# A change to a kernel

A Trainium2 kernel in raw Bass. Each change is traced through the code before it is run; then its result is given, and at the end why.

## The inputs

From the reference program:

~~~python
kernel_name = 'mk_gnn_resnorm_d2_gnn_r8_8b49ae'
~~~

The reference program's inputs, by name, type and shape:

~~~text
x: float32 [12500, 64]
src: int32 [400000]
dst: int32 [400000]
edge_attr_32: float32 [400000, 32]
L0_gnn_W1n: float32 [64, 128]
L0_gnn_b1n: float32 [128]
L0_gnn_W2n: float32 [128, 64]
L0_gnn_b2n: float32 [64]
L0_gnn_W1e: float32 [32, 64]
L0_gnn_b1e: float32 [64]
L0_gnn_W2e: float32 [64, 64]
L0_gnn_b2e: float32 [64]
L0_gnn_res_w: float32 [1]
L0_gnn_dp_scale: float32 [1]
L0_gnn_gamma: float32 [64]
L0_gnn_beta: float32 [64]
L1_gnn_W: float32 [64, 64]
L1_gnn_b: float32 [64]
~~~

## The kernel

This version passes the check below. Parts that the changes do not touch are left out, as marked.

~~~python
import concourse.bass as bass
from concourse import mybir
from contextlib import ExitStack
def gnn_two_layers(nc, x, src, dst, src_t, dst_t, edge_attr, W1n, b1n, W2n, b2n, W1e, b1e, W2e, b2e,
                   res_w, dp_scale, gamma, beta, W, b, out):
    f32, i32, bf16, u8 = mybir.dt.float32, mybir.dt.int32, mybir.dt.bfloat16, mybir.dt.uint8
    ALU, ACT, AX = mybir.AluOpType, mybir.ActivationFunctionType, mybir.AxisListType
    P = 128
    N, D = x.shape
    E, DE = src.shape[0], W1e.shape[0]
    HN = W1n.shape[1]
    EPS = 1e-5
    SLOPE = 0.1
    K = 25
    GE = K * P
    G = E // GE
    assert G * GE == E and HN == P and D == 64 and DE == 32
    B = -(-N // P)
# ... lines 19 to 22 left out
    Q = 4
    S = -(-K // Q)
    W_OF = [min(Q, K - Q * s) for s in range(S)]
    BIAS = 2 * S
    BP = B
    NP = B // 2
    T = E // P
    assert B % 2 == 0 and NP % 2 == 1 and T == G * K and B * P <= 1 << 14
    assert S == 7 and G % 2 == 1 and B < 128
    RB = -(-(N + T) // (4 * P)) * 4
    PITCH = 1 << 14
    COLS = B * P
    IG = 7
    BG = B // IG
# ... lines 37 to 43 stand in the diff
    with ctx:
        def sb(name, shape, dt=f32):
            return ctx.enter_context(nc.sbuf_tensor(name, shape, dt))
        def sem(name):
            return ctx.enter_context(nc.semaphore(name))
        node_rows = nc.dram_tensor("node_rows", [BP * P, D], f32).ap()
        counts = nc.dram_tensor("counts", [RB * P, PITCH], u8).ap()
        hop_parts = nc.dram_tensor("hop_parts", [BP * P, 3 * D], bf16).ap()
        digits = nc.dram_tensor("digits", [12, E], bf16).ap()
        row_ends = nc.dram_tensor("row_ends", [G * P, 1], f32).ap()
        range_dram = nc.dram_tensor("range_dram", [1, P], i32).ap()
        X = sb("X", [P, BP, D])
        PARTS_W = 2 * K * 3 * PW // 2
        TAB_W = (B + 1) * (D + 1)
        WORK_W = 2 * K * D + 2 * S * P
        ROWS_W = 2 * K * D
        arena = sb("arena", [P, TAB_W + WORK_W + ROWS_W + T])
        tab = arena[:, 0:TAB_W]
        work = arena[:, TAB_W:TAB_W + WORK_W]
# ... lines 63 to 65 left out
        HP_W = RB * 3 * D // 2
# ... lines 67 to 70 left out
        raw = arena[:, HP_W + 2 * RAW_W:HP_W + 3 * RAW_W].bitcast(u8)\
            .rearrange("p (a b n) -> p a b n", a=RING, n=P)
        U = sb("U", [P, BP, D])
        H_all = sb("H", [P, B + 1, D])
        H = H_all[:, 0:B, :]
        cell = sb("cell", [P, T], i32)
        msg = work[:, 0:2 * K * D].rearrange("p (q k f) -> p q k f", q=2, k=K)
        ea = work[:, 2 * K * D:WORK_W].rearrange("p (q s e) -> p q s e", q=2, s=S)
        eaT = sb("eaT", [P, 4, P])
        hidden_v = sb("hidden_v", [P, 16 * P])
        hb = hidden_v[:, 0:8 * P].rearrange("p (a e) -> p a e", a=4)
# ... lines 82 to 100 stand in the diff
        block0 = sb("block0", [P, B + 1])
        node_id = sb("node_id", [P, BP])
        ident = sb("ident", [P, P])
        upper_f = sb("upper_f", [P, P])
        ones_b = sb("ones_b", [P, P], bf16)
        zeros_b = sb("zeros_b", [1, 512], bf16)
        ones_ff = sb("ones_ff", [P, P])
        ones_f = ones_ff[0:1, :]
# ... lines 109 to 115 stand in the diff
        tile_of = sb("tile_of", [P, K])
        w1n = sb("w1n", [P, 2, P])
        w2n = sb("w2n", [P, D])
# ... lines 119 to 138 left out
        rng_i = sb("rng_i", [P, 2], i32)
        row0 = sb("row0", [P, 1])
        seg_f = sb("seg_f", [P, NS])
        seg_i = sb("seg_i", [1, 2, NS], i32)
        seg_w = sb("seg_w", [1, 2, NS])
        end_i = sb("end_i", [P, K], i32)
        end_f = sb("end_f", [P, K])
        node_of_row = sb("node_of_row", [P, RB], i32)
        added = sb("added", [P, 2, 2, D])
        dst_g = OH[:, :, :].rearrange("p k e -> p (k e)").bitcast(i32)
        parts_2 = H_all[:, :, :].rearrange("p b f -> p (b f)")[:, 0:PARTS_W].bitcast(bf16)\
            .rearrange("p (q k t f) -> p q k t f", q=2, k=K, t=3)
        src_g = arena[:, TAB_W + WORK_W:TAB_W + WORK_W + GE].bitcast(i32)
        row_t = tab[:, 0:T].bitcast(i32)
        tile_no = tab[:, GE:GE + T].bitcast(i32)
        whole = work[:, 0:GE].bitcast(i32)
# ... lines 155 to 164 stand in the diff
        s_turn = {k: sem(f"{k}_turns") for k in ("sync", "gpsimd", "vector", "scalar")}
        s_fill = sem("fills_landed")
        s_const = sem("constants_made")
# ... lines 168 to 180 left out
        s_nb = sem("node_bias_done")
        s_nl = sem("node_leaky_done")
        s_n2 = sem("node_layer2_done")
        s_nc = sem("node_rows_copied")
        s_nst = sem("node_rows_stored")
        s_ea = [sem(f"edge_features_in{q}") for q in range(2)]
        s_idx = [sem(f"src_indices_in{q}") for q in range(2)]
# ... lines 188 to 190 left out
        s_lk = sem("edge_leaky_done")
        s_l2 = sem("edge_layer2_done")
        s_b3 = sem("edge_bias_parts_made")
        s_msg = sem("messages_made")
# ... lines 195 to 199 left out
        s_digit = sem("digits_made")
        s_digst = [sem(f"digits_stored{a}") for a in range(3)]
        s_endi = sem("row_ends_made")
        s_endst = sem("row_ends_marked")
        s_endld = sem("row_ends_loaded")
        s_endtot = sem("row_ends_summed")
        s_rowno = sem("nodes_of_rows_made")
        s_before = sem("tiles_before_rows_counted")
        s_segc = sem("groups_of_segments_counted")
        s_segs = sem("waits_of_segments_made")
        s_f = sem("digits_of_group_in")
        s_zt = sem("zero_tile_made")
# ... lines 212 to 221 stand in the diff
        s_parts = sem("hop_parts_made")
        s_hin = [sem(f"hop_rows_in{h}") for h in range(2)]
        s_a = [sem(f"counts_in{a}") for a in range(RING)]
        s_conv = [sem(f"counts_converted{a}") for a in range(RING)]
# ... lines 226 to 229 left out
        s_rows = [[sem(f"rows_gathered{q}_{s}") for s in range(S)] for q in range(2)]
# ... lines 231 to 251 left out
        s_marks = [sem(f"visit_marks{s}") for s in range(S)]
        s_used = [sem(f"visit_marks_used{s}") for s in range(S)]
# ... lines 254 to 256 left out
        def step(g, s):
            return g * S + s
        def through(n):
            return n + (1 + BIAS)
# ... lines 261 to 274 left out
        def over(e, count, body, apart=0):
            for i in range(apart):
                body(i, 2 * i, 0)
                body(i, 2 * i + 1, 1)
            with e.Fori(apart, count // 2) as i:
                body(i, i * 2, 0)
                body(i, i * 2 + 1, 1)
            if count % 2:
                body(count // 2, count - 1, 0)
        def over_groups(e, body, apart=0):
            over(e, G, body, apart)
        def group_before(i, g, q):
            return None if isinstance(g, int) and g == 0 else (g - 1, 1 - q)
        def pair_through(j):
            return j + 3
# ... lines 290 to 317 left out
        def mark_and_add(e, regs, g, q, which, ids, table, width):
            seen, last_blk, last_row = regs
            lo, hi = block_range(e, g, which)
            with e.Fori(lo, hi + 1, 2) as blk:
                n = e.snap(seen)
                blk = a_block(blk)
                e.wait_ge(s_marks[S - 1], n + 1)
# ... lines 325 to 338 left out
        def add_last(e, n, last_blk, last_row, table, width):
            first = e.snap(last_blk, min_val=0, max_val=B - 1) * width
            row = sums[:, bass.ds(e.snap(last_row, min_val=0, max_val=1), 1), 0:2 * width]
            e.wait_ge(s_used[S - 1], n + 1)
# ... lines 343 to 346 left out
        def sum_by_node(e, v, regs, g, q, which, parts, width):
# ... lines 348 to 350 left out
            with e.Fori(lo, hi + 1, 2):
# ... lines 352 to 355 left out
                for s in range(S):
                    e.wait_ge(s_marks[s], n + 2)
                    for k in range(Q * s, Q * s + W_OF[s]):
                        for half in range(2):
                            for t in range(3):
                                w = width if t == 0 else D
                                mm = nc.tensor.matmul(sums[:, q, half * width:half * width + w],
                                                      OH[:, k, half * P:(half + 1) * P],
                                                      parts[:, k, t, 0:w], start=False, stop=False)
                    if s == S - 1:
                        mm = nc.tensor.matmul(sums[:, q, 0:2 * width], ones_b[0:1, :],
                                              zeros_b[:, 0:2 * width], start=False, stop=True)
                    mm.then_inc(s_used[s], 1)
# ... lines 369 to 375 left out
        def open_sums(e, regs, width):
            for s in range(S - 1):
                e.sem_inc(s_used[s], 1)
            nc.tensor.matmul(sums[:, 1, 0:2 * width], ones_b[0:1, :], zeros_b[:, 0:2 * width],
                             start=True, stop=True).then_inc(s_used[S - 1], 1)
# ... lines 381 to 389 left out
        def row_of(v, n):
            return v.rearrange("(a n) -> a n", a=1) if n is None else \
                v.rearrange("(a n) -> a n", a=1).to_broadcast([n, v.shape[0]])
        @block.sync
        def _(e):
            e.dma_start(dst_g[0:G, :], dst.rearrange("(g e) -> g e", e=GE)).then_inc(s_dg, 16)
            e.dma_start(src_g[0:G, :], src.rearrange("(g e) -> g e", e=GE)).then_inc(s_gsrc, 16)
            e.dma_start(end_i[0:G, :], dst_t[P - 1:P, :].rearrange("a (g k) -> (a g) k", k=K)).then_inc(s_ends, 16)
            e.dma_start(cell[:, :], src_t).then_inc(s_turned, 16)
            e.dma_start(row_t, dst_t).then_inc(s_turned, 16)
            e.wait_ge(s_wzero, 1)
            e.dma_start(dst_i, dst.rearrange("(g p k) -> p g k", p=P, k=K)).then_inc(s_ids, 16)
            e.dma_start(row_ends.rearrange("(p n) a -> p (n a)", p=P), wT[:, :, :].rearrange("p a f -> p (a f)")
                        [:, 0:G]).then_inc(s_mark0, 16)
            e.wait_ge(s_rngd, 1)
            e.dma_start(range_dram[0:1, 0:G].rearrange("a g -> g a"), rng_i[0:G, 0:1])\
# ... lines 406 to 418 stand in the diff
                if isinstance(j, int) and j == NP - 1:
                    e.dma_start(slot[:, 0, :], x[(B - 2) * P:(B - 1) * P, :]).then_inc(s_xr[q], 16)
                    e.dma_start(slot[0:NL, 1, :], x[(B - 1) * P:N, :]).then_inc(s_xr[q], 16)
# ... lines 422 to 433 stand in the diff
                e.dma_start(ea[:, q, :, :].rearrange("p s e -> p (s e)"), edge_attr[bass.ds(g * P, P), :])\
                    .then_inc(s_ea[q], 16)
                e.wait_ge(s_gram, through(step(g - 1, S - 1)))
                e.sem_inc(s_turn["sync"], 1)
                e.dma_start(left[2:8, :], digits[6:12, bass.ds(first, GE)]).then_inc(s_f, 16)
                e.dma_start(right[0:6, :], digits[0:6, bass.ds(first, GE)]).then_inc(s_f, 16)
                e.wait_ge(s_msg, through(step(g - 2, S - 1)))
# ... lines 441 to 450 stand in the diff
            e.dma_start(X[0:NL, B - 1, :], x[(B - 1) * P:N, :]).then_inc(s_xld, 16)
            def load_counts(h, seg, ig):
                r0, r1 = SEGS[h][seg]
                n0 = loads_before(h, seg, ig)
                with e.Fori(0, (r1 - r0) // RING) as n:
                    for a in range(RING):
                        e.wait_ge(s_conv[a], n + (n0 + 1))
                        e.dma_start(raw[:, a, :, :].rearrange("p b n -> p (b n)"),
                                    counts[bass.ds((n * RING + (r0 + a)) * P, P),
                                           ig * BG * P:(ig + 1) * BG * P]).then_inc(s_a[a], 16)
            e.wait_ge(s_segs, 1)
            for h in range(2):
                for seg in range(len(SEGS[h])):
                    if h == 0:
                        for q in range(2):
                            if seg < NS:
                                e.wait_ge(s_put[q], e.value_load(seg_i[0:1, q, seg:seg + 1], min_val=1,
                                                                 max_val=16 * K * ((G + 1) // 2)))
                                e.sem_inc(s_turn["sync"], 1)
                            else:
                                e.wait_ge(s_put[q], 16 * K * ((G + 1 - q) // 2))
# ... lines 472 to 477 left out
            e.wait_ge(s_out, 32)
        @block.gpsimd
        def _(e):
# ... lines 481 to 487 stand in the diff
            e.iota(iota_2[:, :], [[1, 2 * P]], base=0, **small)
            e.iota(block0[:, :], [[P, B + 1]], base=0, **small)
# ... lines 490 to 502 stand in the diff
            e.wait_ge(s_endi, 1)
            for k in range(K):
# ... lines 505 to 531 stand in the diff
                    e.indirect_dma_start(
# ... lines 533 to 545 stand in the diff
            e.wait_ge(s_wzero, 1)
            loads = [(w1n[0:D, 0, :], W1n), (w1n[D:P, 1, :], W1n), (w2n[:, :], W2n),
                     (b1n_c[:, :], b1n.rearrange("(n a) -> n a", a=1)), (b2n_r[:, :], row_of(b2n, None)),
                     (w2e[0:D, 0, :], W2e), (w2e[D:P, 1, :], W2e), (b2e_f[:, :], row_of(b2e, 3)),
# ... lines 550 to 556 left out
            assert len(loads) == N_LOADS
            for to, of in loads:
                e.dma_start(to, of).then_inc(s_load, 16)
            e.sem_inc(s_xTs, 2)
            e.sem_inc(s_nb, 2)
            e.wait_ge(s_load, 16 * N_LOADS)
            def node_copies(i, j, q):
                e.wait_ge(s_xT, pair_through(j))
                e.wait_ge(s_n1, pair_through(j - 2))
                nc.scalar.activation(eaT[:, q, :], bank[0][:, q * P:(q + 1) * P],
                                     ACT.Copy).then_inc(s_xTs, 1)
                e.wait_ge(s_n1, pair_through(j))
                e.wait_ge(s_nl, pair_through(j - 2))
                nc.scalar.activation(hb[:, q, :], bank[1 + q][:, 0:2 * P], ACT.Identity,
                                     bias=b1n_c[:, :]).then_inc(s_nb, 1)
            over(e, NP, node_copies)
            e.sem_inc(s_eb, BIAS)
            e.sem_inc(s_same, BIAS)
            for a in (1, 3):
                e.sem_inc(s_conv[a], 1)
            def mark_same(g, q, s):
                w = W_OF[s]
                e.wait_ge(s_gram, through(step(g, s)))
                if s == 0:
                    e.wait_ge(s_eq, g + 1)
                nc.scalar.activation(same[q][:, tiles(s), :],
                                     bank[5][:, 0:w * P].rearrange("p (k e) -> p k e", e=P),
                                     ACT.Relu, bias=one, scale=-1.0).then_inc(s_same, 1)
            def add_bias(g, s):
                parts, cols = (P, 2 * P) if W_OF[s] == Q else (D, P)
                e.wait_ge(s_l1, through(step(g, s)))
                e.wait_ge(s_lk, through(before4(g, s)))
# ... lines 589 to 592 left out
            def high_of_step(g, q, s):
                e.wait_ge(s_msg, through(step(g, s)))
                make_high(e, v2, g, q, msg[:, q, tiles(s), 0:D], parts_2[:, q, tiles(s), 0, 0:D],
                          signal=(s == S - 1))
            e.sem_inc(v2.high, 2)
            e.sem_inc(v2.low, 2)
# ... lines 599 to 618 left out
            def convert_counts(h, seg, ig):
                r0, r1 = SEGS[h][seg]
                n0 = loads_before(h, seg, ig)
                with e.Fori(0, (r1 - r0) // RING) as n:
                    for a in (1, 3):
                        e.wait_ge(s_a[a], (n + (n0 + 1)) * 16)
                        e.wait_ge(s_afree[a], n + (n0 + 1))
                        nc.scalar.activation(ring[:, a, :, :], raw[:, a, :, :], ACT.Copy).then_inc(s_conv[a], 1)
# ... lines 627 to 636 left out
            for h in range(2):
                last = nc.scalar.activation(wT[h * D:(h + 1) * D, h, :], bank[3][h * D:(h + 1) * D, 0:D],
                                            ACT.Copy)
            last.then_inc(s_wTs, 1)
            e.sem_inc(s_hTs, 2)
            def h2_copies(i, j, q):
                e.wait_ge(s_hT, pair_through(j))
                e.wait_ge(s_lin, pair_through(j - 2))
                nc.scalar.activation(eaT[:, q, :], bank[0][:, q * P:(q + 1) * P],
                                     ACT.Copy).then_inc(s_hTs, 1)
            over(e, NP, h2_copies)
            deviation(3)
        @block.tensor
        def _(e):
            regs = [e.alloc_register(f"pe_{name}") for name in ("seen", "free")]
            e.reg_mov(regs[0], 0)
            for s_of, n in ((s_xT, 2), (s_n1, 2), (s_n2, 2), (s_l1, BIAS), (s_l2, BIAS),
                            (s_gram, BIAS), (v2.done, 2), (s_hT, 2), (s_lin, 2),
                            *((f, 1) for f in s_afree)):
# ... lines 656 to 667 stand in the diff
                nc.tensor.transpose(bank[0][:, q * P:(q + 1) * P],
                                    ea[:, q, 0, :], ident[:, :]).then_inc(s_xT, 1)
                e.wait_ge(s_xTs, pair_through(j))
                e.wait_ge(s_nb, pair_through(j - 2))
                for h in range(2):
                    mm = nc.tensor.matmul(bank[1 + q][:, h * P:(h + 1) * P], w1n[:, h, :],
                                          eaT[:, q, :], start=True, stop=True)
                mm.then_inc(s_n1, 1)
                e.wait_ge(s_nl, pair_through(j))
                e.wait_ge(s_nc, pair_through(j - 2))
                for h in range(2):
                    o = bank[3 + q][:, h * D:(h + 1) * D]
                    nc.tensor.matmul(o, ones_f[:, :], b2n_r[:, :], start=True, stop=False)
# ... lines 681 to 707 stand in the diff
                if W_OF[s] == Q:
                    for h in range(2):
                        mm = nc.tensor.matmul(o[:, h * P:(h + 1) * P], w1e[:, h, :], ea[:, q, s, :],
                                              start=True, stop=True)
                else:
                    mm = nc.tensor.matmul(o[0:D, 0:P], w1e[0:DE, 0, 0:D], ea[0:DE, q, s, :],
                                          start=True, stop=True)
                mm.then_inc(s_l1, 1)
            def layer2(g, s):
                w = W_OF[s]
                e.wait_ge(s_lk, through(step(g, s)))
                e.wait_ge(s_msg, through(before(g, s)))
                o = edge_out(s)
                nc.tensor.matmul(o[:, 0:w * D], ones_b[0:3, :],
                                 b2e_3[:, :].unsqueeze(1).to_broadcast([3, w, D]), start=True, stop=False)
                if w == Q:
                    for h in range(2):
                        mm = nc.tensor.matmul(o[:, h * P:(h + 1) * P], hl[:, s % 4, h * P:(h + 1) * P],
                                              w2e[:, :, :].rearrange("p t f -> p (t f)"),
                                              start=False, stop=(h == 1))
                else:
                    mm = nc.tensor.matmul(o[:, 0:D], hl[0:D, s % 4, 0:P], w2e[0:D, 0, :],
                                          start=False, stop=True)
                mm.then_inc(s_l2, 1)
# ... lines 732 to 735 left out
            def edge_network(i, g, q):
                for s in range(S):
                    if (t := ahead(g, q, s + 2)) is not None:
                        if t[2] == 0:
                            e.wait_ge(s_ea[1 - q], (i + 1 + q) * 16)
                        layer1(*t)
                    layer2(g, s)
                    compare_edges(g, s)
# ... lines 744 to 754 stand in the diff
                before_it = len(hop_bank) * rounds_before(h, seg, ig)
                for j, o in enumerate(hop_bank):
                    if before_it:
                        e.wait_ge(s_taken, before_it - len(hop_bank) + j + 1)
                    nc.tensor.matmul(o[:, 0:6 * D], ones_b[0:1, :], zeros_b[:, 0:6 * D], start=True, stop=False)
                with e.Fori(0, (r1 - r0) // RING) as n:
                    for a in range(RING):
                        e.wait_ge(s_conv[a], n + (n0 + 2))
                        moving = hop_in[:, bass.ds(n * RING + (r0 + a), 1), :].rearrange("p a f -> p (a f)")
                        for b in range(BG):
                            o = hop_bank[b // 2][:, b % 2 * 3 * D:(b % 2 + 1) * 3 * D]
                            mm = nc.tensor.matmul(o, ring[:, a, b, :], moving, start=False, stop=False)
                        mm.then_inc(s_afree[a], 1)
                for o in hop_bank:
                    nc.tensor.matmul(o[:, 0:6 * D], ones_b[0:1, :], zeros_b[:, 0:6 * D], start=False, stop=True)\
                        .then_inc(s_bank, 1)
            for h in range(2):
                e.wait_ge(s_hin[h], 16 * RB)
# ... lines 773 to 776 left out
            nc.tensor.transpose(bank[3][:, 0:D], w_sb[:, :, :].rearrange("p a f -> p (a f)"),
                                ident[0:D, 0:D]).then_inc(s_wT, 1)
            e.wait_ge(s_wTs, 1)
            def last_product(i, j, q):
                e.wait_ge(s_h2, pair_through(j))
                e.wait_ge(s_hTs, pair_through(j - 2))
                nc.tensor.transpose(bank[0][:, q * P:(q + 1) * P],
                                    hb[:, q, 0:P], ident[:, :]).then_inc(s_hT, 1)
                e.wait_ge(s_hTs, pair_through(j))
                e.wait_ge(s_res, pair_through(j - 2))
                for h in range(2):
                    o = bank[1 + q][:, h * D:(h + 1) * D]
                    nc.tensor.matmul(o, ones_f[:, :], b_r[:, :], start=True, stop=False)
                    mm = nc.tensor.matmul(o, eaT[:, q, :], wT[:, h, :],
                                          start=False, stop=True)
                mm.then_inc(s_lin, 1)
            over(e, NP, last_product)
        @block.vector
        def _(e):
            done = [0]
            def link(ins):
                done[0] += 1
                ins.then_inc(s_dv, 1)
                e.wait_ge(s_dv, done[0])
            regs = [e.alloc_register(f"dve_{name}") for name in ("seen", "blk", "row")]
            e.reg_mov(regs[0], 0)
            first_row(e, regs)
            def pack_ranges(low_high):
                link(nc.vector.scalar_tensor_tensor(
# ... lines 806 to 816 stand in the diff
            nc.vector.memset(wT[:, :, :], 0.0)
            nc.vector.memset(ea[:, :, 0, :], 0.0).then_inc(s_wzero, 1)
            e.wait_ge(s_dg, 16)
            link(nc.vector.tensor_reduce(rng_f[0:G, 0:1], dst_g[0:G, :], AX.X, ALU.min))
            link(nc.vector.tensor_reduce(rng_f[0:G, 1:2], dst_g[0:G, :], AX.X, ALU.max))
# ... lines 822 to 827 left out
            link(nc.vector.tensor_tensor(end_f[0:G, :], end_f[0:G, :], tile_of[0:G, :], ALU.add))
            nc.vector.tensor_copy(end_i[0:G, :], end_f[0:G, :]).then_inc(s_endi, 1)
            link(nc.vector.tensor_copy(row0[0:G, :], dst_g[0:G, 0:1]))
# ... lines 831 to 841 stand in the diff
                n = made[0]
                if n >= 3:
                    e.wait_ge(s_digst[n % 3], 16 * stores_to(n % 3, n))
                op(digit[n % 3][0:G, :]).then_inc(s_digit, 1)
                made[0] += 1
                e.wait_ge(s_digit, made[0])
            link(nc.vector.memset(norms[0:G, :], 0.0))
            for ids in (src_g, dst_g):
                for shift in (True, False):
# ... lines 851 to 855 left out
                    x_now = digit[(made[0] - 1) % 3][0:G, :]
                    keep_digit(lambda o: nc.vector.tensor_scalar(o, x_now, -2.0, None, ALU.mult))
                    twice = digit[(made[0] - 1) % 3][0:G, :]
# ... lines 859 to 868 left out
            e.wait_ge(s_endld, 16)
            nc.vector.tensor_reduce(ended[0:RB, :], ends, AX.X, ALU.add).then_inc(s_endtot, 1)
            link(nc.vector.tensor_copy(ends_2[:, 0, :], ends))
            for n in range(7):
                d, now, to = 1 << n, n % 2, 1 - n % 2
                link(nc.vector.tensor_copy(ends_2[:, to, 0:d], ends_2[:, now, 0:d]))
                link(nc.vector.tensor_tensor(ends_2[:, to, d:], ends_2[:, now, d:], ends_2[:, now, 0:P - d], ALU.add))
            link(nc.vector.tensor_tensor(ends_2[:, 0, :], ends_2[:, 1, :], ends, ALU.subtract))
            e.wait_ge(s_before, 1)
            link(nc.vector.tensor_copy(ended_before[0:RB, :], bank[4][0:RB, 0:1]))
            link(nc.vector.tensor_scalar(ends_2[:, 0, :], ends_2[:, 0, :], ended_before[0:RB, :], None, ALU.add))
            link(nc.vector.tensor_tensor(ends_2[:, 0, :], row_no[0:RB, :], ends_2[:, 0, :], ALU.subtract))
            nc.vector.tensor_scalar(ends_2[:, 0, :], ends_2[:, 0, :], 0.0, float(B * P - 1), ALU.max, ALU.min)\
                .then_inc(s_rowno, 1)
            e.wait_ge(s_before, 2)
            link(nc.vector.tensor_copy(node_of_row[:, :], bank[4][:, P:P + RB]))
            link(nc.vector.tensor_copy(seg_w[:, 1, :], bank[5][0:1, 0:NS]))
            link(nc.vector.tensor_scalar(seg_w[:, 0, :], seg_w[:, 1, :], 1.0, None, ALU.add))
            link(nc.vector.tensor_copy(seg_i[:, :, :], seg_w[:, :, :]))
            link(nc.vector.tensor_scalar(seg_i[:, :, :], seg_i[:, :, :], 1, None, ALU.arith_shift_right))
# ... lines 889 to 911 stand in the diff
                link(nc.vector.tensor_tensor(b2e_f[:, :], b2e_f[:, :], b2e_p[:, part, :], ALU.subtract))
            link(nc.vector.tensor_scalar(b2e_3[:, :], b2e_p[:, 0, :], ident[0:3, 0:1], None, ALU.mult))
            for part in range(1, 3):
                link(nc.vector.scalar_tensor_tensor(
                    out=b2e_3[:, :], in0=b2e_p[:, part, :], scalar=ident[0:3, part:part + 1],
                    in1=b2e_3[:, :], op0=ALU.mult, op1=ALU.add))
            e.sem_inc(s_b3, 1)
            e.wait_ge(s_ids, 16)
            e.wait_ge(s_rngld[0], 16)
            def leaky(g, s):
                parts, cols = (P, 2 * P) if W_OF[s] == Q else (D, P)
                e.wait_ge(s_eb, through(step(g, s)))
                e.wait_ge(s_l2, through(before4(g, s)))
                nc.vector.scalar_tensor_tensor(
                    out=hl[0:parts, s % 4, 0:cols], in0=hb[0:parts, s % 4, 0:cols], scalar=SLOPE,
                    in1=hb[0:parts, s % 4, 0:cols], op0=ALU.mult, op1=ALU.max).then_inc(s_lk, 1)
            leaky(0, 0)
            def messages(i, g, q):
                def message(s):
                    w = W_OF[s]
                    e.wait_ge(s_l2, through(step(g, s)))
                    e.wait_ge(s_rows[q][s], (i + 1) * (16 * w))
                    nc.vector.tensor_tensor(msg[:, q, tiles(s), 0:D],
                                            edge_out(s)[:, 0:w * D].rearrange("p (k f) -> p k f", f=D),
                                            rows[:, q, tiles(s), :], ALU.mult).then_inc(s_msg, 1)
                e.wait_ge(v2.low, g + 1)
                for s in range(S):
                    if (t := ahead(g, q, s + 1)) is not None:
                        leaky(t[0], t[2])
                    if s > 0:
                        message(s - 1)
                message(S - 1)
                make_rest1(e, v2, g, msg[:, q, :, 0:D], parts_2[:, q])
# ... lines 945 to 968 stand in the diff
                link(nc.vector.tensor_reduce(mean[:, :], t, AX.X, ALU.add))
                link(nc.vector.tensor_scalar(mean[:, :], mean[:, :], 1.0 / D, None, ALU.mult))
                link(nc.vector.tensor_tensor(t, t, spread(mean[:, :]), ALU.subtract))
                link(nc.vector.tensor_tensor(squares, t, t, ALU.mult))
                link(nc.vector.tensor_reduce(var[:, :], squares, AX.X, ALU.add))
                nc.vector.tensor_scalar(var[:, :], var[:, :], 1.0 / D, EPS, ALU.mult, ALU.add)\
# ... lines 975 to 977 left out
                link(nc.vector.tensor_tensor(to, t, spread(std[:, :]), ALU.mult))
            e.wait_ge(s_load, 16 * N_LOADS)
            e.wait_ge(s_xld, 32)
            e.wait_ge(s_nst, 16)
            nc.vector.tensor_scalar(var[:, :], agg0[:, :, D], 1.0, None, ALU.add).then_inc(s_var, 1)
            link(nc.vector.tensor_tensor(scale[:, :], scl[:, 0:1], scl[:, 1:2], ALU.mult))
            link(nc.vector.scalar_tensor_tensor(out=U[:, :, :], in0=agg0[:, :, 0:D], scalar=scale[:, 0:1],
                                                in1=X[:, :, :], op0=ALU.mult, op1=ALU.add))
# ... lines 986 to 993 left out
            def make_parts():
# ... lines 995 to 999 left out
                e.sem_inc(s_parts, 1)
                link(nc.vector.memset(H_all[:, :, :], 0.0))
            def convert_counts(h, seg, ig):
                r0, r1 = SEGS[h][seg]
                n0 = loads_before(h, seg, ig)
                with e.Fori(0, (r1 - r0) // RING) as n:
                    for a in (0, 2):
                        e.wait_ge(s_a[a], (n + (n0 + 1)) * 16)
                        e.wait_ge(s_afree[a], n + (n0 + 1))
                        nc.vector.tensor_copy(ring[:, a, :, :], raw[:, a, :, :]).then_inc(s_conv[a], 1)
            def add_sums(h):
                n = len(hop_bank) * rounds_before(h, 0, 0)
                for seg in range(len(SEGS[h])):
                    for ig in range(IG):
                        convert_counts(h, seg, ig)
                        for j, o in enumerate(hop_bank):
# ... lines 1016 to 1019 left out
                            nc.vector.tensor_reduce(added[:, n % 2, :, :],
                                                    o[:, 0:6 * D].rearrange("p (b t f) -> p b f t", b=2, t=3),
                                                    AX.X, ALU.add).then_inc(s_taken, 1)
                            e.wait_ge(s_taken, n + 1)
                            nc.vector.tensor_tensor(H[:, b:b + 2, :], H[:, b:b + 2, :], added[:, n % 2, :, :],
                                                    ALU.add).then_inc(s_added2, 1)
# ... lines 1026 to 1034 left out
            e.sem_inc(s_turn["vector"], 1)
            def h2_and_residual(i, j, q):
                pair = bass.ds(j * 2, 2)
                h2 = hb[:, q, 0:P].rearrange("p (b f) -> p b f", f=D)
                e.wait_ge(s_hT, pair_through(j - 2))
                nc.vector.tensor_tensor(h2, H[:, pair, :], U[:, pair, :], ALU.add).then_inc(s_ha, 1)
                e.wait_ge(s_ha, j + 1)
                nc.vector.tensor_tensor(h2, h2, dinv[:, pair].unsqueeze(2).to_broadcast([P, 2, D]),
                                        ALU.mult).then_inc(s_h2, 1)
                e.wait_ge(s_lin, pair_through(j))
                nc.vector.tensor_tensor(H[:, pair, :], X[:, pair, :],
                                        bank[1 + q][:, 0:P].rearrange("p (b f) -> p b f", f=D),
                                        ALU.add).then_inc(s_res, 1)
            over(e, NP, h2_and_residual)
            e.wait_ge(s_res, pair_through(NP - 1))
            norm(H[:, :, :], H[:, :, :], U[:, :, :], 3)
            e.sem_inc(s_fin, 1)
# ... lines 1052 to 1075 left out
~~~

## The check

Each version is built for the chip and then run in the instruction-level simulator with its race detector on. The run must end, and the outputs must be finite and agree with the reference within bounds. A version can fail by a data race, a semaphore race, a deadlock, NaN or inf, wrong values, a read of memory that it has not written, or a refusal by the build. The simulator fills memory that was never written with NaN and refuses most reads of bytes that still belong to an earlier tile.

## Change 1, to the kernel above

~~~diff
--- before.py
+++ after.py
@@ -37,7 +37,10 @@
     RING = 4
     SEGS = [[(0, 48), (48, 80), (80, 100), (100, 112), (112, RB)], [(0, RB)]]
     NS = len(SEGS[0]) - 1
-    HEAD = 12
+    HEAD = 35
+    BETWEEN, FROM = 6, 28
+    FILLS = 3
+    assert (G - FROM) * BETWEEN <= HEAD * K and NP + FILLS * FROM >= RB + 2 * FILLS
     assert RB == G - 1 and BG * IG == B and BG % 2 == 0 and BG // 2 == 7
     assert all(r % RING == 0 for segs in SEGS for seg in segs for r in seg)
     ctx = ExitStack()
@@ -82,19 +85,16 @@
         hl = hidden_v[:, 8 * P:16 * P].rearrange("p (a e) -> p a e", a=4)
         OH = sb("OH", [P, K, 2 * P], bf16)
         idx = sb("idx", [P, 2, K], i32)
-        pick = sb("pick", [P, 4, P], bf16)
-        ident_b = sb("ident_b", [P, P], bf16)
+        weight = sb("weight", [P, T], u8)
         X_flat = X[:, :, :].rearrange("p b f -> p (b f)")
         U_flat = U[:, :, :].rearrange("p b f -> p (b f)")
         left = X_flat[0:8, 0:GE // 2].bitcast(bf16)
         right = X_flat[0:8, GE // 2:GE].bitcast(bf16)
         same = [X_flat[:, GE:GE + K * P // 2].bitcast(bf16).rearrange("p (k e) -> p k e", k=K),
                 U_flat[:, 4096:4096 + K * P // 2].bitcast(bf16).rearrange("p (k e) -> p k e", k=K)]
-        ZW = COLS // 8
-        zero_t = U_flat[:, 0:ZW // 4].bitcast(u8)
-        nearer = U_flat[:, 800:800 + -(-T // 2)].bitcast(bf16)[:, 0:T]
-        later = U_flat[:, 2400:2400 + -(-T // 2)].bitcast(bf16)[:, 0:T]
-        assert ZW // 4 <= 800 and GE + K * P // 2 <= BP * D and 4096 + K * P // 2 <= BP * D
+        ZW = COLS // 4
+        zero_t = X_flat[:, GE + K * P // 2:GE + K * P // 2 + ZW // 4].bitcast(u8)
+        assert GE + K * P // 2 + ZW // 4 <= (BP - 1) * D and 4096 + K * P // 2 <= BP * D
         iota_n = sb("iota_n", [P, P])
         iota_2 = sb("iota_2", [P, 2 * P], bf16)
         local = sb("local", [P, 2, K])
@@ -109,7 +109,7 @@
         one = ones_ff[:, 0:1]
         ends = hidden_v[0:RB, 0:P]
         ends_2 = hidden_v[0:RB, P:3 * P].rearrange("p (a n) -> p a n", a=2)
-        row_no = hidden_v[:, 3 * P:4 * P]
+        row_no = sb("row_no", [P, P])
         ended = sb("ended", [P, 1])
         ended_before = sb("ended_before", [P, 1])
         tile_first = sb("tile_first", [P, 1])
@@ -155,10 +155,8 @@
         norms = X_flat[:, 0:GE]
         digit = [H_all[:, :, :].rearrange("p b f -> p (b f)")[:, a * GE // 2:(a + 1) * GE // 2].bitcast(bf16)
                  for a in range(3)]
-        repeated = work[:, 0:T].bitcast(i32)
         DIGIT_ROWS = [r for k in range(4) for r in ([6 + k], [2 + k])] + [[0, 10], [1, 11]]
         N_DIGITS = len(DIGIT_ROWS)
-        weight = OH[:, :, :].rearrange("p k e -> p (k e)")[:, 0:T // 2 + 1].bitcast(u8)[:, 0:T]
         rng_d = sb("rng_d", [1, 1, P], i32)
         bank = [ctx.enter_context(nc.psum_tensor(f"bank{i}", [P, 512], f32)) for i in range(6)]
         sums = ctx.enter_context(nc.psum_tensor("sums", [P, 2, 512], f32))
@@ -212,10 +210,7 @@
         s_fill0 = sem("counts_zeroed")
         s_gram = sem("edges_compared")
         s_same = sem("equal_edges_marked")
-        s_col = sem("equal_edges_before_counted")
-        s_near = sem("equal_edges_before_kept")
-        s_eq = sem("equal_edges_after_counted")
-        s_cells = sem("cells_and_weights_made")
+        s_eq = sem("counts_of_group_made")
         s_xz = sem("x_rows_free")
         s_put = [sem(f"cells_written{q}") for q in range(2)]
         s_pst = sem("hop_parts_stored")
@@ -406,13 +401,10 @@
                 .then_inc(s_rngst, 16)
             e.wait_ge(s_rngst, 16)
             e.dma_start(rng_d[0:1, 0, 0:G], range_dram[0:1, 0:G]).then_inc(s_rngld[0], 16)
-            e.wait_ge(s_endst, 16 * K)
-            e.dma_start(ends, row_ends[0:RB * P, :].rearrange("(r p) a -> r (p a)", p=P)).then_inc(s_endld, 16)
-            for n in range(N_DIGITS):
-                e.wait_ge(s_digit, n + 1)
-                for to in DIGIT_ROWS[n]:
-                    e.dma_start(digits[to:to + 1, :].rearrange("a (g e) -> (a g) e", e=GE),
-                                digit[n % 3][0:G, :]).then_inc(s_digst[n % 3], 16)
+            e.wait_ge(s_zt, 1)
+            def zero_counts(n):
+                e.dma_start(counts[bass.ds(n * P, P), 0:COLS].rearrange("p (n z) -> p n z", z=ZW),
+                            zero_t.unsqueeze(1).to_broadcast([P, COLS // ZW, ZW])).then_inc(s_fill0, 16)
             def load_pair(i, j, q):
                 e.wait_ge(s_xT, pair_through(j - 2))
                 slot = ea[:, q, 0, :].rearrange("p (b f) -> p b f", b=2)
@@ -422,12 +414,19 @@
                 else:
                     e.dma_start(slot, x[bass.ds(j * (2 * P), 2 * P), :]
                                 .rearrange("(b p) f -> p b f", p=P)).then_inc(s_xr[q], 16)
+                zero_counts(j)
             over(e, NP, load_pair)
             e.wait_ge(s_nc, pair_through(NP - 1))
             e.dma_start(node_rows.rearrange("(b p) f -> p b f", p=P), U[:, :, :]).then_inc(s_nst, 16)
+            e.wait_ge(s_endst, 16 * K)
+            e.dma_start(ends, row_ends[0:RB * P, :].rearrange("(r p) a -> r (p a)", p=P)).then_inc(s_endld, 16)
+            for n in range(N_DIGITS):
+                e.wait_ge(s_digit, n + 1)
+                for to in DIGIT_ROWS[n]:
+                    e.dma_start(digits[to:to + 1, :].rearrange("a (g e) -> (a g) e", e=GE),
+                                digit[n % 3][0:G, :]).then_inc(s_digst[n % 3], 16)
             for a in range(3):
                 e.wait_ge(s_digst[a], 16 * stores_to(a, N_DIGITS))
-            e.wait_ge(s_zt, 1)
             def load_features(i, g, q):
                 first = e.snap(g * GE)
                 e.wait_ge(s_l1, through(step(g - 2, S - 1)))
@@ -441,10 +440,17 @@
                 e.sem_inc(s_turn["sync"], 1)
                 e.dma_start(idx[:, q, :], src[bass.ds(first, GE)].rearrange("(p k) -> p k", k=K))\
                     .then_inc(s_idx[q], 16)
-                if not isinstance(g, int) or g < RB:
-                    e.dma_start(counts[bass.ds(g * P, P), 0:COLS].rearrange("p (n z) -> p n z", z=ZW),
-                                zero_t.unsqueeze(1).to_broadcast([P, 8, ZW])).then_inc(s_fill0, 16)
-            over_groups(e, load_features)
+            def load_and_fill(g):
+                load_features(g // 2, g, g % 2)
+                for n in range(NP + FILLS * g, min(NP + FILLS * (g + 1), RB)):
+                    zero_counts(n)
+            for g in range(FROM):
+                load_and_fill(g)
+            with e.Fori(FROM // 2, G // 2) as i:
+                load_features(i, i * 2, 0)
+                load_features(i, i * 2 + 1, 1)
+            load_features(G // 2, G - 1, 0)
+            e.wait_ge(s_fill0, 16 * RB)
             e.wait_ge(s_xz, 1)
             e.dma_start(X[:, 0:B - 1, :],
                         x[0:(B - 1) * P, :].rearrange("(b p) f -> p b f", p=P)).then_inc(s_xld, 16)
@@ -481,7 +487,6 @@
             e.memset(ident[:, :], 0.0).then_inc(s_fill, 1)
             e.memset(upper_f[:, :], 1.0).then_inc(s_fill, 1)
             e.memset(ones_b[:, :], 1.0).then_inc(s_fill, 1)
-            e.memset(pick[:, :, :], 1.0).then_inc(s_fill, 1)
             e.memset(zeros_b[:, :], 0.0)
             e.memset(ones_ff[:, :], 1.0).then_inc(s_fill, 1)
             small = dict(channel_multiplier=0, allow_small_or_imprecise_dtypes=True)
@@ -490,13 +495,11 @@
             lanes = dict(allow_small_or_imprecise_dtypes=True)
             e.iota(tile_of[:, :], [[1, K]], base=0, channel_multiplier=K, **lanes)
             e.iota(tile_first[:, :], [[0, 1]], base=0, channel_multiplier=K, **lanes)
-            e.iota(row_no, [[1, P]], base=0, channel_multiplier=P, **lanes)
+            e.iota(row_no[:, :], [[1, P]], base=0, channel_multiplier=P, **lanes)
             e.iota(tile_no, [[1, T]], base=0, channel_multiplier=0)
-            e.wait_ge(s_fill, 5)
+            e.wait_ge(s_fill, 4)
             e.affine_select(out=ident[:, :], in_=ident[:, :], compare_op=ALU.not_equal, fill=1.0,
                             base=0, pattern=[[-1, P]], channel_multiplier=1)
-            e.affine_select(out=pick[:, :, :], in_=pick[:, :, :], compare_op=ALU.is_ge, fill=0.0,
-                            base=0, pattern=[[0, 4], [-1, P]], channel_multiplier=1)
             e.affine_select(out=upper_f[:, :], in_=upper_f[:, :], compare_op=ALU.is_gt, fill=0.0,
                             base=0, pattern=[[1, P]], channel_multiplier=-1).then_inc(s_const, 1)
             e.wait_ge(s_mark0, 16)
@@ -505,27 +508,36 @@
                 e.indirect_dma_start(
                     out=row_ends, out_offset=bass.IndirectOffsetOnAxis(ap=end_i[0:G, k:k + 1], axis=0),
                     in_=ones_ff[0:G, 0:1], in_offset=None).then_inc(s_endst, 16)
-            def gather_nodes(i, g, q):
-                e.wait_ge(s_msg, through(step(g - 2, S - 1)))
-                e.wait_ge(s_idx[q], (i + 1) * 16)
-                e.wait_ge(s_nst, 16)
-                e.sem_inc(s_turn["gpsimd"], 1)
+            def gather_nodes(g):
+                q = g % 2
+                if g >= 2:
+                    e.wait_ge(s_msg, through(step(g - 2, S - 1)))
+                e.wait_ge(s_idx[q], (g // 2 + 1) * 16)
                 for k in range(K):
                     e.indirect_dma_start(
                         out=rows[:, q, k, :], out_offset=None, in_=node_rows,
                         in_offset=bass.IndirectOffsetOnAxis(ap=idx[:, q, k:k + 1], axis=0),
                     ).then_inc(s_rows[q][k // Q], 16)
-            over_groups(e, gather_nodes)
-            def put_cells(g):
-                q = g % 2
-                if g >= 2:
-                    e.wait_ge(s_put[q], 16 * K * (g // 2))
-                for t in range(g * K, (g + 1) * K):
+            def put_cells(first, last):
+                for t in range(first, last):
+                    g = t // K
+                    q = g % 2
+                    if t % K == 0:
+                        e.wait_ge(s_eq, g + 3)
+                        if g >= 2:
+                            e.wait_ge(s_put[q], 16 * K * (g // 2))
                     e.indirect_dma_start(
                         out=put_to,
                         out_offset=bass.IndirectOffsetOnAxis(ap=cell[:, t:t + 1], axis=0),
-                        in_=weight[:, t:t + 1], in_offset=None,
-                        bounds_check=RB * P * PITCH - 1, oob_is_err=False).then_inc(s_put[q], 16)
+                        in_=weight[:, t:t + 1], in_offset=None).then_inc(s_put[q], 16)
+            e.wait_ge(s_nst, 16)
+            for g in range(G):
+                gather_nodes(g)
+                if g == FROM:
+                    e.wait_ge(s_fill0, 16 * RB)
+                if g >= FROM:
+                    put_cells(BETWEEN * (g - FROM), BETWEEN * (g - FROM + 1))
+            put = BETWEEN * (G - FROM)
             def gather_hop(h):
                 e.wait_ge(s_pst, 16 * (h + 1))
                 for r in range(RB):
@@ -533,13 +545,9 @@
                         out=hop_in[:, r, :], out_offset=None, in_=hop_parts,
                         in_offset=bass.IndirectOffsetOnAxis(ap=node_of_row[:, r:r + 1], axis=0),
                     ).then_inc(s_hin[h], 16)
-            e.wait_ge(s_fill0, 16 * RB)
-            e.wait_ge(s_cells, 1)
-            for g in range(HEAD):
-                put_cells(g)
+            put_cells(put, HEAD * K)
             gather_hop(0)
-            for g in range(HEAD, G):
-                put_cells(g)
+            put_cells(HEAD * K, T)
             gather_hop(1)
         @block.scalar
         def _(e):
@@ -656,12 +664,6 @@
                 e.sem_inc(s_of, n)
             e.wait_ge(s_const, 1)
             e.wait_ge(s_load, 16 * N_LOADS)
-            e.wait_ge(s_endtot, 1)
-            nc.tensor.matmul(bank[4][0:RB, 0:1], upper_f[0:RB, 0:RB], ended[0:RB, :], start=True, stop=True)
-            nc.tensor.matmul(bank[5][0:1, 0:NS], ones_ff[0:G, 0:1], seg_f[0:G, :], start=True, stop=True)\
-                .then_inc(s_before, 1)
-            e.wait_ge(s_rowno, 1)
-            nc.tensor.transpose(bank[4][:, P:P + RB], ends_2[:, 0, :], ident[0:RB, 0:RB]).then_inc(s_before, 1)
             def node_network(i, j, q):
                 e.wait_ge(s_xr[q], (i + 1) * 16 if not (isinstance(j, int) and j == NP - 1) else (i + 2) * 16)
                 e.wait_ge(s_xTs, pair_through(j - 2))
@@ -681,27 +683,26 @@
                     mm = nc.tensor.matmul(o, hl[:, q, h * P:(h + 1) * P], w2n[:, :], start=False, stop=True)
                 mm.then_inc(s_n2, 1)
             over(e, NP, node_network)
+            e.wait_ge(s_nc, pair_through(NP - 1))
+            e.wait_ge(s_endtot, 1)
+            nc.tensor.matmul(bank[4][0:RB, 0:1], upper_f[0:RB, 0:RB], ended[0:RB, :], start=True, stop=True)
+            nc.tensor.matmul(bank[5][0:1, 0:NS], ones_ff[0:G, 0:1], seg_f[0:G, :], start=True, stop=True)\
+                .then_inc(s_before, 1)
+            e.wait_ge(s_rowno, 1)
+            nc.tensor.transpose(bank[4][:, P:P + RB], ends_2[:, 0, :], ident[0:RB, 0:RB]).then_inc(s_before, 1)
+            e.wait_ge(s_segs, 1)
             e.wait_ge(s_rngld[0], 16)
             open_sums(e, None, D + 1)
             def compare_edges(g, s):
                 w = W_OF[s]
                 if s == 0:
                     e.wait_ge(s_f, 32 * (g + 1))
-                    e.wait_ge(s_near, g + 1)
                 e.wait_ge(s_same, through(step(g, s) - 1))
-                nc.tensor.matmul(bank[5][:, 0:w * P], ident_b[:, :],
-                                 pick[:, 0:w, :].rearrange("p k e -> p (k e)"), start=True, stop=False)
                 for k in range(w):
                     edges = slice((Q * s + k) * P, (Q * s + k + 1) * P)
                     mm = nc.tensor.matmul(bank[5][:, k * P:(k + 1) * P], left[:, edges], right[:, edges],
-                                          start=False, stop=(k == w - 1))
+                                          start=True, stop=True)
                 mm.then_inc(s_gram, 1)
-            def count_nearer(g, q):
-                e.wait_ge(s_same, through(step(g, S - 1)))
-                for k in range(K):
-                    mm = nc.tensor.matmul(bank[5][:, k:k + 1], same[q][:, k, :], ones_b[:, 0:1],
-                                          start=True, stop=True)
-                mm.then_inc(s_col, 1)
             def layer1(g, q, s):
                 e.wait_ge(s_eb, through(before(g, s)))
                 o = hidden(s)
@@ -744,11 +745,9 @@
                 if (t := group_before(i, g, q)) is not None:
                     e.wait_ge(v2.low, t[0] + 3)
                     sum_by_node(e, v2, regs, *t, 0, parts_2[:, t[1]], D + 1)
-                count_nearer(g, q)
             over_groups(e, edge_network, apart=1)
             e.wait_ge(v2.low, G - 1 + 3)
             sum_by_node(e, v2, regs, G - 1, 0, 0, parts_2[:, 0], D + 1)
-            e.wait_ge(s_cells, 1)
             def hop(h, seg, ig):
                 r0, r1 = SEGS[h][seg]
                 n0 = loads_before(h, seg, ig)
@@ -806,11 +805,12 @@
                     out=rng_f[0:G, 0:1], in0=low_high[0:G, 1:2], scalar=256.0, in1=low_high[0:G, 0:1],
                     op0=ALU.mult, op1=ALU.add))
                 nc.vector.tensor_copy(rng_i[0:G, 0:1], rng_f[0:G, 0:1]).then_inc(s_rngd, 1)
-            for s_of, n in ((s_nl, 2), (s_nc, 2), (s_lk, BIAS), (s_msg, BIAS), (s_eq, 2), (s_near, 1), *((s_conv[a], 1) for a in (0, 2)),
+            for s_of, n in ((s_nl, 2), (s_nc, 2), (s_lk, BIAS), (s_msg, BIAS), (s_eq, 2), *((s_conv[a], 1) for a in (0, 2)),
                             (s_h2, 2), (s_res, 2)):
                 e.sem_inc(s_of, n)
             for counter in (s_added, *s_marks):
                 e.sem_inc(counter, 1)
+            nc.vector.memset(zero_t, 0.0).then_inc(s_zt, 1)
             nc.vector.memset(w1e[:, :, :], 0.0)
             nc.vector.memset(w2e[:, :, :], 0.0)
             nc.vector.memset(w1n[:, :, :], 0.0)
@@ -831,11 +831,20 @@
             link(nc.vector.tensor_tensor(row0[0:G, :], row0[0:G, :], tile_first[0:G, :], ALU.add))
             for i, (_, r1) in enumerate(SEGS[0][:NS]):
                 link(nc.vector.tensor_scalar(seg_f[0:G, i:i + 1], row0[0:G, :], float(P * r1), None, ALU.is_lt))
-            link(nc.vector.tensor_copy(ident_b[:, :], ident[:, :]))
             e.wait_ge(s_turned, 32)
             link(nc.vector.tensor_tensor(row_t, row_t, tile_no, ALU.add))
             link(nc.vector.tensor_scalar(row_t, row_t, 14, None, ALU.logical_shift_left))
             link(nc.vector.tensor_tensor(cell[:, :], cell[:, :], row_t, ALU.bitwise_or))
+            def node_values(i, j, q):
+                e.wait_ge(s_nb, pair_through(j))
+                e.wait_ge(s_n2, pair_through(j - 2))
+                nc.vector.scalar_tensor_tensor(out=hl[:, q, :], in0=hb[:, q, :], scalar=SLOPE,
+                                               in1=hb[:, q, :], op0=ALU.mult, op1=ALU.max).then_inc(s_nl, 1)
+                e.wait_ge(s_n2, pair_through(j))
+                nc.vector.tensor_copy(U[:, bass.ds(j * 2, 2), :],
+                                      bank[3 + q][:, 0:2 * D].rearrange("p (b f) -> p b f", f=D))\
+                    .then_inc(s_nc, 1)
+            over(e, NP, node_values)
             e.wait_ge(s_gsrc, 16)
             made = [0]
             def keep_digit(op):
@@ -889,23 +898,11 @@
             link(nc.vector.tensor_copy(seg_w[:, :, :], seg_i[:, :, :]))
             link(nc.vector.tensor_scalar(seg_w[:, :, :], seg_w[:, :, :], float(16 * K), 1.0, ALU.mult, ALU.max))
             nc.vector.tensor_copy(seg_i[:, :, :], seg_w[:, :, :]).then_inc(s_segs, 1)
-            def node_values(i, j, q):
-                e.wait_ge(s_nb, pair_through(j))
-                e.wait_ge(s_n2, pair_through(j - 2))
-                nc.vector.scalar_tensor_tensor(out=hl[:, q, :], in0=hb[:, q, :], scalar=SLOPE,
-                                               in1=hb[:, q, :], op0=ALU.mult, op1=ALU.max).then_inc(s_nl, 1)
-                e.wait_ge(s_n2, pair_through(j))
-                nc.vector.tensor_copy(U[:, bass.ds(j * 2, 2), :],
-                                      bank[3 + q][:, 0:2 * D].rearrange("p (b f) -> p b f", f=D))\
-                    .then_inc(s_nc, 1)
-            over(e, NP, node_values)
             for a in range(3):
                 e.wait_ge(s_digst[a], 16 * stores_to(a, N_DIGITS))
             nc.vector.memset(parts_2[:, :, :, 0, D:PW], 1.0)
             nc.vector.memset(left, 1.0)
             nc.vector.memset(right, 1.0)
-            e.wait_ge(s_nst, 16)
-            nc.vector.memset(zero_t, 0.0).then_inc(s_zt, 1)
             e.wait_ge(s_load, 16 * N_LOADS)
             for part in range(3):
                 link(nc.vector.tensor_copy(b2e_p[:, part, :], b2e_f[:, :]))
@@ -945,24 +942,16 @@
                 if (t := group_before(i, g, q)) is not None:
                     mark_and_add(e, regs, *t, 0, dst_flat, tab, D + 1)
                 make_rest2(e, v2, g, msg[:, q, :, 0:D], parts_2[:, q])
-                e.wait_ge(s_col, g + 1)
-                nc.vector.tensor_copy(nearer[:, bass.ds(g * K, K)], bank[5][:, 0:K]).then_inc(s_near, 1)
                 e.wait_ge(s_same, through(step(g, S - 1)))
-                with nc.allow_low_precision(reason="a count of at most 127 is exact in bf16"):
-                    nc.vector.tensor_reduce(later[:, bass.ds(g * K, K)], same[q], AX.X, ALU.add).then_inc(s_eq, 1)
+                with nc.allow_low_precision(reason="a count of at most 128 is exact in a byte"):
+                    nc.vector.tensor_reduce(weight[:, bass.ds(g * K, K)], same[q], AX.X, ALU.add).then_inc(s_eq, 1)
             over_groups(e, messages, apart=1)
             mark_and_add(e, regs, G - 1, 0, 0, dst_flat, tab, D + 1)
             add_last(e, e.snap(regs[0]), regs[1], regs[2], tab, D + 1)
             e.wait_ge(s_added, e.snap(regs[0]) + 2)
             wide = [P, B, D]
             e.wait_ge(s_eq, G + 2)
-            e.wait_ge(s_near, G + 1)
-            link(nc.vector.tensor_scalar(repeated, nearer, 0.5, float(1 << 29), ALU.is_gt, ALU.mult))
-            link(nc.vector.tensor_tensor(cell[:, :], cell[:, :], repeated, ALU.bitwise_or))
-            link(nc.vector.tensor_scalar(weight, later, 1.0, None, ALU.add))
-            e.sem_inc(s_cells, 1)
             nc.vector.memset(X[:, B - 1, :], 0.0).then_inc(s_xz, 1)
-            e.wait_ge(s_fill0, 16 * RB)
             def spread(t):
                 return t.unsqueeze(2).to_broadcast(wide)
             def norm(t, to, squares, n):
~~~

### Trace

1. The diff, in order.
- Constants: HEAD 12→35; new BETWEEN, FROM, FILLS and an assert.
- Buffers: `pick` and `ident_b` go. `weight` becomes its own u8 tile. `zero_t` moves from U to X_flat with ZW=COLS//4. `nearer`, `later` and `repeated` go. `row_no` becomes its own tile.
- Semaphores: s_col, s_near and s_cells go.
- Sync: `s_zt` is waited for before `load_pair`, which also zero-fills counts. The ends load and digit stores move behind the node_rows store. The `s_zt` wait before `load_features` goes. Fills follow the groups, and `s_fill0` is waited for before `s_xz`.
- GpSimd: four fills; static gathers; puts interleaved from group 28; bounds check dropped.
- Tensor: matmuls on bank 4/5 for row counts move behind the node network, with an `s_segs` wait. `compare_edges` loses the mask matmul. `count_nearer` goes.
- Vector: the `zero_t` memset moves to the front, `node_values` moves before the digits, and the `s_nst` wait and old memset go. The counts reduce goes straight to `weight`. The final cell/weight ops and `s_fill0` wait go.

2. Numbers. BG=14 and IG=7 give B=98, NP=49, COLS=12544. RB=G-1, RB a multiple of 4 and RB=ceil((N+25G)/512)*4, with N in 12417..12544, fit G=125, RB=124, T=3125. The asserts give 97*6=582 <= 875 and 49+84=133 >= 130. Both hold.

3. Fills. `load_pair` issues rows 0..48. Group 0 issues 49..51, and group 24 issues 121..123. Groups 25..27 issue none. The total is 124, so `s_fill0` reaches 16*124, the value waited for.

4. Is `zero_t` overlapped? It spans X_flat 4800..5584 (784 words). `norms`, `left` and `right` lie in 0..3200, and `same[0]` in 3200..4800. The memset of `X[:, B-1, :]` is at 6208..6272. The X load follows sync's `e.wait_ge(s_fill0, 16 * RB)`. This placement is clean, and 3136 bytes times 4 is 12544.

5. `ends` and `ends_2` share hidden_v 0..3P with `hb[:, 0:2]`. The ends load now follows `e.wait_ge(s_nc, pair_through(NP - 1))`, and every `s_nc` follows that pair's read of hb. Edge writes of hb follow layer1, which follows tensor's `e.wait_ge(s_segs, 1)`. Ordered both ways.

6. Banks 4 and 5. Tensor waits for all of `s_nc` before the count matmuls. Vector's copies from both banks precede `s_segs`, which tensor awaits before edge work. In `compare_edges` each matmul has start=True on its own 128 columns and nothing accumulates. The Trainium skill states that the flag clears bits and not data, so the earlier columns survive.

7. Could `same[1]` (U 4096..5696) be written while the node_rows DMA still reads U, now that vector no longer waits for `s_nst` early? Group 1's gram follows layer2 of group 1, which waits on an earlier `s_msg`. A message needs `s_rows`, and gpsimd gathers only after `e.wait_ge(s_nst, 16)`. `before` is not printed, but the message chain supplies the order.

8. Weights. Relu(1-distance) summed over all e gives the full count of equal edges, at most 128, which fits u8. Duplicates in one scatter write equal values, so the surviving one is right. The largest row, about 12499+3124, is below 15872, so no index needs the bounds check.

9. Puts. At g=28 gpsimd waits for all fills; sync issues the last after `load_features` of group 24, which needs only messages through group 22. Tile t=0 waits `s_eq >= 3`; initial 2 plus group 0 gives 3. By g=124, tile 581 lies in group 23, long finished. No cycle. Reuse of `s_put[q]` is still guarded at each t%25==0.

10. `s_fill` counts ident, upper_f, ones_b and ones_ff, which is 4 as waited. Space grows by 3125+512 less 1024+256, about 2.3 KiB. The total cannot be formed from the printed lines.

11. The removed `s_zt` wait. In the old vector code the order was `nc.vector.memset(left, 1.0)`, `nc.vector.memset(right, 1.0)`, the `s_nst` wait, then the `zero_t` memset with `.then_inc(s_zt, 1)`. Sync waited for `s_zt` immediately before `load_features`. That wait therefore also placed the digit loads into left/right behind the two memsets. Now `s_zt` fires at the start of vector, and sync waits for it before `load_pair`. Does another wait replace it?

12. Sync after the last digit store: `e.wait_ge(s_digst[a], 16 * stores_to(a, N_DIGITS))` for three a, then `load_and_fill(0)`. Its waits at g=0 are as follows.
- `s_l1 >= through(step(-2, 6))` = -8+15 = 7, and `s_l1` starts with BIAS=14.
- `s_gram >= through(step(-1, 6))` = -1+15 = 14, which tensor's initial increment of 14 supplies at its start.

So `e.dma_start(left[2:8, :], digits[6:12, ...])` and `e.dma_start(right[0:6, :], ...)` issue as soon as the digit stores land.

13. Vector at that time: after the last digit it still runs `s_endld`, the seven prefix steps over `ends_2`, two `s_before` round trips with tensor and the segment arithmetic. Only then come its `s_digst` waits, the parts_2 memset and the memsets of left and right. Both sides depend on `s_digst`; neither depends on the other.

14. Could a later-looking edge close it? `s_f` is awaited only by tensor. `s_segs` is awaited by sync only before `load_counts`. Tensor's `s_segs` wait delays gram but not the g=0 loads, whose gram threshold is already met. Lines 434 to 440 are printed in full and hold no further wait. Nothing orders the two writes of left[2:8] and right[0:6].

15. Consequence. The DMA normally lands before the memset, which then overwrites group 0's digits with 1.0. Group 0's counts would be wrong as well, but the unordered write pair in SBUF occurs first.

16. The removed waits on `s_cells`: tensor's hop work follows `e.wait_ge(s_hin[h], 16 * RB)`, which follows `s_pst` and thus vector's aggregate work. Raw loads follow `s_xz`. These close.

17. Forecast: the race detector should report vector's memset of `left`/`right` against sync's first digit loads. The race is present on every schedule and precedes any output comparison. No build refusal or deadlock was found.

Verdict before the run: it fails with a data race (chance of passing: 4 in 100).

### Result

The version failed with a data race.

~~~text
RaceCondition: Single-core race (core 0)
WRITE(X) without proper synchronization with prior op WRITE(X) that updates digits_of_group_in to 16, but this WRITE only waited on digits_of_group_in >= 0. The prior op is SDMA packets on HWDGE queue of SP (qSPDynamicHW) engines 0,1,2,3,4,5 (#122 on engine 0).
Prior Instruction I-141 :  SP DMACopy out=[dt.bfloat16@X_set+25088:[[12544, 6], [1, 3200]]] in=[dt.bfloat16@digits_set+2400000:[[400000, 6], [1, 3200]]] queue=qSPDynamicHW mode=Copy oob_is_err=True cce_op=AluOpType.bypass single_packet=False ant_dge_precooked=True  update:S[digits_of_group_in]+=16
Current Instruction I-31006 : DVE Memset out=[dt.bfloat16@X_set:[[12544, 8], [1, 3200]]] mode=Const constant=16256 
~~~

## Trying a fix

Steps 11 to 14 found this fault. I-141 is sync's load of left[2:8], six rows of 3200 bf16, which raises `s_f` to 16; I-31006 is vector's eight-row memset of `left`, which has waited only for `s_f` >= 0.

~~~diff
--- before.py
+++ after.py
@@ -428,4 +428,5 @@
             for a in range(3):
                 e.wait_ge(s_digst[a], 16 * stores_to(a, N_DIGITS))
+            e.wait_ge(s_zt, 2)
             def load_features(i, g, q):
                 first = e.snap(g * GE)
@@ -903,5 +904,5 @@
             nc.vector.memset(parts_2[:, :, :, 0, D:PW], 1.0)
             nc.vector.memset(left, 1.0)
-            nc.vector.memset(right, 1.0)
+            nc.vector.memset(right, 1.0).then_inc(s_zt, 1)
             e.wait_ge(s_load, 16 * N_LOADS)
             for part in range(3):
~~~

The second count of `s_zt` comes after both memsets on vector's queue, so both digit loads follow them. The early wait for 1 stays valid, since the second increment follows the first. Vector needs nothing from group 0 before these memsets, so no cycle appears. No space is added. The remaining risk is a fault hidden so far: repeated cells in one scatter, or an order resting on left-out lines. Chance of passing: 80 in 100.

The patched version passed the check.

The pass confirms that the second count of `s_zt` orders both digit loads after the memsets, and that no deadlock follows; the patched version was not run on a chip. It cures the fault. Standing ahead of `load_features`, the wait also holds back group 0's edge features and the count fills from row 49 on, an overlap given up. In this run neither risk named in the forecast showed as a fault.

## Why change 1 failed

The rule comes from the Trainium skill: engines run in parallel, and unsynchronised access to the same memory is a real hazard. Before the change, the `s_zt` increment stood behind both memsets and sync's wait for it ahead of `load_features`; that pair protected `right` as well. By the code, a late memset would replace group 0's digits with ones, so the results on a chip could be wrong too (not run).

The trace in hindsight. The forecast was right. Step 11 decided it: the old `s_zt` wait "also placed the digit loads into left/right behind the two memsets". Step 12's thresholds recount correctly: -8+15 = 7 and -1+15 = 14, both met by the initial increments.

Step 9 is false where it says that `load_features` of group 24 "needs only messages through group 22". It also waits for `s_gram` at `through(step(g - 1, S - 1))`, the comparisons of group 23. The conclusion stands, since gpsimd has gathered past group 23 by then.

Step 14 is false where it says that lines 434 to 440 "hold no further wait": they end with `e.wait_ge(s_msg, through(step(g - 2, S - 1)))`, which step 12's list also omits. That wait stands after both digit loads, so it orders nothing before them and the conclusion holds.

Step 7 leaned on the unprinted `before`; for step 8 the bound N <= 12544 gives row 15667, still below 15872. Step 15's "normally lands before the memset" was a guess; the message's order bears it out for this run alone.

The patched version keeps the moved fills, banks, puts and space, and its pass settles those doubts for the simulator.

To carry over. When a semaphore's increment or wait is moved or removed, list the other instructions that stood before the old increment and those that stood after the old wait, and check that some wait, or a chain of waits and queue order, still orders each pair on the same bytes.
